# A change to a kernel

A Trainium2 kernel in Tile. Each change is traced through the code before it is run; then its result is given, and at the end why.

## The inputs

From the reference program:

~~~python
kernel_name = 'mk_seq_preln_d2_jaxref_r4_9938b0'
~~~

The reference program's inputs, by name, type and shape:

~~~text
L0_attn_x: float32 [4, 1024, 256]
L0_attn_W_qkv: float32 [256, 768]
L0_attn_W_out: float32 [256, 256]
L0_ffn_gate_w: float32 [256, 8]
L0_ffn_gate_b: float32 [8]
L0_ffn_rw1: float32 [8, 256, 512]
L0_ffn_rb1: float32 [8, 512]
L0_ffn_rw2: float32 [8, 256, 512]
L0_ffn_rb2: float32 [8, 512]
L0_ffn_rw3: float32 [8, 512, 256]
L0_ffn_rb3: float32 [8, 256]
L0_ffn_sw1: float32 [2, 256, 512]
L0_ffn_sb1: float32 [2, 512]
L0_ffn_sw2: float32 [2, 256, 512]
L0_ffn_sb2: float32 [2, 512]
L0_ffn_sw3: float32 [2, 512, 256]
L0_ffn_sb3: float32 [2, 256]
L1_attn_wq: float32 [256, 256]
L1_attn_bq: float32 [256]
L1_attn_wk: float32 [256, 256]
L1_attn_bk: float32 [256]
L1_attn_wv: float32 [256, 256]
L1_attn_bv: float32 [256]
L1_attn_wo: float32 [256, 256]
L1_attn_bo: float32 [256]
L1_attn_gamma: float32 [256]
L1_attn_beta: float32 [256]
L1_ffn_gate_w: float32 [256, 8]
L1_ffn_experts: float32 [8, 256, 256]
~~~

## The kernel

This version passes the check below. Parts that the changes do not touch are left out, as marked.

~~~python
from contextlib import ExitStack
import concourse.bass as bass
import concourse.tile as tile
from concourse import mybir
from concourse._compat import with_exitstack
from concourse.masks import make_identity
F32 = mybir.dt.float32
F32R = mybir.dt.float32r
BF16 = mybir.dt.bfloat16
I32 = mybir.dt.int32
U32 = mybir.dt.uint32
AF = mybir.ActivationFunctionType
ALU = mybir.AluOpType
AX = mybir.AxisListType
PSUM = bass.MemoryType.PSUM
P = 128
D = 256
NB = 4
S = 1024
NT = NB * S // P
UT = 4
UN = UT * P
NU = NT // UT
H = 16
DH = 16
WIN = 64
# ... lines 27 to 29 left out
CAP = S // E
EPS = 1e-5
CLIP = 1e-6
NEG = -1e30
@with_exitstack
def two_layers(
    ctx: ExitStack,
    tc: tile.TileContext,
    x_in: bass.AP,
    w_qkv: bass.AP,
    w_out: bass.AP,
    gate0_w: bass.AP,
    gate0_b: bass.AP,
    rw1: bass.AP,
    rb1: bass.AP,
    rw2: bass.AP,
    rb2: bass.AP,
    rw3: bass.AP,
    rb3: bass.AP,
    sw1: bass.AP,
    sb1: bass.AP,
    sw2: bass.AP,
    sb2: bass.AP,
    sw3: bass.AP,
    sb3: bass.AP,
    wq: bass.AP,
    bq: bass.AP,
    wk: bass.AP,
    bk: bass.AP,
    wv: bass.AP,
    bv: bass.AP,
    wo: bass.AP,
    bo: bass.AP,
    gamma: bass.AP,
    beta: bass.AP,
    gate1_w: bass.AP,
    experts: bass.AP,
    out: bass.AP,
):
    nc = tc.nc
    mm = nc.tensor.matmul
    in_turn = []
    def on_tensor(do, *args, **kw):
        if not in_turn:
            return do(*args, **kw)
        with ExitStack() as behind:
            for ins in in_turn[1:]:
                behind.enter_context(tc.issue_after(ins))
            done = do(*args, **kw)
        in_turn[1:] = [done.ins]
        return done
    def mm_on(*args, **kw):
        return on_tensor(nc.tensor.matmul, *args, **kw)
    def turn_on(*args, **kw):
        return on_tensor(nc.tensor.transpose, *args, **kw)
    const = ctx.enter_context(tc.tile_pool(name="const", bufs=1))
    small = ctx.enter_context(tc.tile_pool(name="small", bufs=3))
    work = ctx.enter_context(tc.tile_pool(name="work", bufs=3))
    banks = ctx.enter_context(ExitStack())
    sets = {}
    def open_banks(**sizes):
        banks.close()
        sets.clear()
        for name, n in sizes.items():
            sets[name] = banks.enter_context(
                tc.tile_pool(name=f"ps_{name}", bufs=n, space=PSUM)
            )
    def open_pairs():
        open_banks(two=3, acc=1, misc=1)
    def two_banks():
        return sets["two"].tile([P, 1024], F32, tag="two", name="two")
    def lone_bank(name: str):
        name = name if name in sets else "one"
        return sets[name].tile([P, 512], F32, tag=name, name=name)
    def bank_pair():
        if "one" in sets:
            return [lone_bank("one") for _ in range(2)]
        two = two_banks()
        return [two[:, :512], two[:, 512:]]
    def acc_bank():
# ... lines 110 to 116 stand in the diff
    turns = []
    x_rows = x_in.rearrange("b s d -> (b s) d")
    out_rows = out.rearrange("b s d -> (b s) d")
    x_t = []
    for i in range(NT):
        xt = const.tile([P, D], F32, tag=f"x{i}", name=f"x{i}")
        nc.sync.dma_start(out=xt, in_=x_rows[i * P : (i + 1) * P, :])
        x_t.append(xt)
    ident = const.tile([P, P], F32, tag="ident", name="ident")
    make_identity(nc, ident)
    eps_t = const.tile([P, 1], F32, tag="eps", name="eps_t")
    nc.vector.memset(eps_t, EPS)
    dsel = const.tile([P, P], F32, tag="dsel", name="dsel")
    nc.gpsimd.memset(dsel, 0.0)
    nc.gpsimd.affine_select(
        out=dsel,
        in_=dsel,
        compare_op=ALU.not_equal,
        fill=1.0,
        base=-DH,
        pattern=[[-32, 4], [0, 32]],
        channel_multiplier=1,
    )
    minus_row = const.tile([P, 1], F32, tag="minus_row", name="minus_row")
    nc.vector.tensor_reduce(minus_row, dsel, AX.X, ALU.max, negate=True)
    mv_all = const.tile([P, NT, 2], F32, tag="mv_all", name="mv_all")
    rstd_all = const.tile([P, NT], F32, tag="rstd_all", name="rstd_all")
    def note(i: int):
        st = small.tile([P, 6], F32, tag="st", name="st")
        nc.vector.bn_stats(st, x_t[i])
        nc.vector.bn_aggr(mv_all[:, i, :], st)
    def roots(i0: int, i1: int):
        std = small.tile([P, NT], F32, tag="std", name="std")
        nc.scalar.activation(std[:, i0:i1], mv_all[:, i0:i1, 1], AF.Sqrt, bias=eps_t)
        nc.vector.reciprocal(rstd_all[:, i0:i1], std[:, i0:i1])
    def normalise(*args, **kw):
        for _ in normalise_steps(*args, **kw):
            pass
    def normalise_steps(
        u: int, xnT, base: int, each=None, into=None, bank=one_bank
    ):
        for j in range(UT):
            i = u * UT + j
            xn = into(i) if into else work.tile([P, D], F32, tag="xn", name="xn")
            nc.vector.tensor_scalar(
                xn, x_t[i], mv_all[:, i, 0:1], rstd_all[:, i : i + 1], ALU.subtract, ALU.mult
            )
            if each is not None:
                each(i, xn)
            tp = bank()
            for kc in range(2):
                nc.tensor.transpose(tp[:, kc * P : (kc + 1) * P], xn[:, kc * P : (kc + 1) * P], ident)
            nc.scalar.copy(
                xnT[:, :, (i - base) * P : (i - base + 1) * P],
                tp[:, : 2 * P].rearrange("p (k t) -> p k t", k=2),
            )
            yield
    with ExitStack() as lc:
# ... lines 175 to 181 stand in the diff
        )
        wqk_t = []
        with tc.tile_pool(name="a0_raw", bufs=1) as rpool:
            for n in range(2):
                w_raw = rpool.tile([P, 2, D], F32, name=f"w_raw{n}")
                nc.scalar.dma_start(
                    out=w_raw,
                    in_=w_qkv[:, n * D : (n + 1) * D].rearrange("(k p) e -> p k e", p=P),
                )
                w_t = wpool.tile([P, 2, D], F32, name=f"wqk_t{n}")
                for kc in range(2):
                    for j in range(2):
                        half = slice(j * P, (j + 1) * P)
                        (nc.vector if j else nc.gpsimd).tensor_copy(
                            w_t[:, kc, half].rearrange("p (r g d) -> p g r d", r=4, d=DH),
                            w_raw[:, kc, half].rearrange("p (g r d) -> p g r d", r=4, d=DH),
                        )
                wqk_t.append(w_t)
        wo_t = wpool.tile([P, 2, D], F32, name="wo0_t")
        nc.scalar.dma_start(out=wo_t, in_=w_out.rearrange("(k p) e -> p k e", p=P))
        behind_f = wpool.tile([P, WIN], F32, name="behind_f")
        nc.gpsimd.memset(behind_f, 0.0)
        for h in range(2):
            rows = slice(WIN * h, WIN * h + WIN)
            nc.gpsimd.affine_select(
                out=behind_f[rows], in_=behind_f[rows], compare_op=ALU.is_ge, fill=1.0,
                base=0, pattern=[[-1, WIN]], channel_multiplier=1,
            )
        behind = wpool.tile([P, 1, WIN], I32, name="behind")
        nc.vector.tensor_copy(behind[:, 0, :], behind_f)
        low_rows = wpool.tile([P, 1], F32, name="low_rows")
        spread = wpool.tile([P, P], F32, name="spread")
        nc.gpsimd.memset(spread, 0.0)
        nc.gpsimd.affine_select(
            out=spread.rearrange("p (r c) -> p r c", r=4)[:, :, :DH],
            in_=spread.rearrange("p (r c) -> p r c", r=4)[:, :, :DH],
            compare_op=ALU.not_equal, fill=1.0,
            base=0, pattern=[[-32, 4], [-1, DH]], channel_multiplier=1,
        )
        nc.vector.tensor_reduce(low_rows, spread, AX.X, ALU.max)
        zeros = spread[:DH]
        nc.vector.memset(zeros, 0.0)
        q_buf, k_buf = [], []
        for n in range(2):
            q = wpool.tile([P, 4, S], F32, name=f"qT{n}")
            nc.vector.memset(q[:, 1::2], 0.0)
            q_buf.append(q)
            k = wpool.tile([P, 4, S], F32, name=f"kT{n}")
            k_buf.append(k)
        vals, mixed, xns = {}, {}, {}
        def centre(u: int):
            for i in range(u * UT, u * UT + UT):
                xns[i] = pool.tile([P, D], F32, tag="xn0", name="xn0", bufs=UT)
                nc.vector.tensor_scalar(
                    xns[i], x_t[i], mv_all[:, i, 0:1], rstd_all[:, i : i + 1],
                    ALU.subtract, ALU.mult,
# ... lines 238 to 244 stand in the diff
        def project(u: int):
            b, uu = divmod(u, S // UN)
            ahead = list(range((u + 1) * UT, (u + 4) * UT)) if u in (1, 4) else []
            def more():
                if ahead:
                    for t in ahead[:2]:
                        note(t)
# ... lines 252 to 259 stand in the diff
                    turn_on(tp[:, kc * P : (kc + 1) * P], xn[:, kc * P : (kc + 1) * P], ident)
                nc.scalar.copy(
# ... lines 262 to 267 stand in the diff
            q, k = q_buf[b % 2], k_buf[b % 2]
            if b < 2 and uu == 0:
                nc.vector.tensor_copy(
                    k[:, 1::2].rearrange("p (g o) s -> p g o s", o=1),
                    minus_row.unsqueeze(1).unsqueeze(1).to_broadcast([P, 2, 1, S]),
                )
            for n in range(2):
                for j in range(2):
                    ps = misc_bank()
                    for kc in range(2):
                        mm_on(
                            ps,
                            lhsT=wqk_t[n][:, kc, j * P : (j + 1) * P],
                            rhs=xnT[:, kc, :],
                            start=(kc == 0),
                            stop=(kc == 1),
                        )
                    if n:
                        nc.vector.tensor_scalar(
                            k[:, 2 * j, cols], ps, low_rows, minus_row, ALU.mult, ALU.add
                        )
                        high = pool.tile([P, UN], F32, tag="high", name="high")
                        nc.scalar.copy(high, ps)
                    else:
                        high = q[:, 2 * j, cols]
                        nc.scalar.activation(high, ps, AF.Copy, scale=DH**-0.5)
                    for r in range(4):
                        nc.sync.dma_start(
                            out=(k if n else q)[32 * r : 32 * r + DH, 2 * j + 1, cols],
                            in_=high[32 * r + DH : 32 * r + 32],
                        )
                        for g in range(2 * j, 2 * j + (1 if b < 2 else 2)) if n == 0 else ():
                            nc.sync.dma_start(
                                out=q[32 * r + DH : 32 * r + DH + 1, g, cols].rearrange(
                                    "o (a c) -> o a c", c=P
                                ),
                                in_=zeros[4 * r : 4 * r + 4],
# ... lines 305 to 336 stand in the diff
            q, k = q_buf[b % 2], k_buf[b % 2]
            scs = [misc_bank() for _ in range(4)]
            for g in range(4):
                for h in range(2):
                    own = t * P + WIN * h
                    for r in range(4):
                        rows = slice(32 * r, 32 * r + 32)
                        out = scs[r][WIN * h : WIN * h + WIN]
                        parts = (
                            [(0, k[rows, g, own - WIN : own + WIN])]
                            if own
                            else [
                                (0, k[rows, g, 0:1].to_broadcast([32, WIN])),
                                (WIN, k[rows, g, :WIN]),
                            ]
                        )
                        for n, (c, keys) in enumerate(parts):
                            mm_on(
                                out[:, g * P + c : g * P + c + keys.shape[-1]],
                                lhsT=q[rows, g, own : own + WIN],
                                rhs=keys,
                                start=(g == 0 and n == 0),
                                stop=(g == 3 and n == len(parts) - 1),
                                skip_group_check=True,
                            )
            tops[i] = small.tile([P, 4, 4], F32, tag="top0", name="top0")
            for r, sc in enumerate(scs):
                by_group = sc.rearrange("p (g o c) -> p g o c", g=4, o=2)
                nc.vector.copy_predicated(
                    by_group[:, :, 1], behind.to_broadcast([P, 4, WIN]), by_group[:, :, 0]
                )
                nc.vector.tensor_reduce(tops[i][:, r, :], by_group[:, :, 1], AX.X, ALU.max)
        def put_maxima(i: int):
            b, t = divmod(i, ST)
            ps = misc_bank()
            turn_on(ps[:H, :P], tops.pop(i).rearrange("p r g -> p (r g)"), ident)
            topT = small.tile([H, P], F32, tag="topT", name="topT")
            nc.vector.tensor_copy(topT, ps[:H, :P])
            for r in range(4):
                nc.sync.dma_start(
                    out=q_buf[b % 2][32 * r + DH : 32 * r + DH + 1, :, t * P : (t + 1) * P],
                    in_=topT[4 * r : 4 * r + 4, :],
                )
        def weigh(i: int):
            b, t = divmod(i, ST)
            q, k = q_buf[b % 2], k_buf[b % 2]
            scs = [misc_bank() for _ in range(4)]
            c = t * P
            for g in range(4):
                for h in range(2):
                    pieces = (
                        [(0, P, c + WIN * h)]
                        if h == 0 or t == 0
                        else [(0, WIN, c - WIN), (WIN, P, c + WIN)]
                    )
                    for n, (c0, c1, key) in enumerate(pieces):
                        for r in range(4):
                            rows = slice(32 * r, 32 * r + 32)
                            mm_on(
                                scs[r][WIN * h : WIN * h + WIN, g * P + c0 : g * P + c1],
                                lhsT=k[rows, g, key : key + WIN],
                                rhs=q[rows, g, c + c0 : c + c1],
                                start=(g == 0 and n == 0),
                                stop=(g == 3 and n == len(pieces) - 1),
                                skip_group_check=True,
                            )
            pt = pool.tile([P, 4, 4, 2, WIN], F32, tag="pT0", name="pT0", bufs=LAG + 2)
            for r, sc in enumerate(scs):
                nc.scalar.activation(
                    pt[:, r], sc.rearrange("p (g o c) -> p g o c", g=4, o=2), AF.Exp
                )
            for ab in range(2):
                heads = pt[:, 2 * ab : 2 * ab + 2].rearrange("p r g o c -> p (r g) o c")
                for h in range(2):
                    rows = slice(WIN * h, WIN * h + WIN)
                    for o in range(2):
                        part = heads[rows, :, o]
                        if o == h:
                            nc.gpsimd.affine_select(
                                out=part, in_=part, compare_op=ALU.is_ge, fill=0.0,
                                base=0, pattern=[[0, 8], [1, WIN]], channel_multiplier=-1,
                            )
                        elif h == 1 and t == 0:
                            nc.gpsimd.memset(part, 0.0)
                        else:
                            nc.gpsimd.affine_select(
                                out=part, in_=part, compare_op=ALU.is_ge, fill=0.0,
                                base=-1, pattern=[[0, 8], [-1, WIN]], channel_multiplier=1,
                            )
            return pt
        def sums(i: int, pt, oT_ps):
            v, w = vals.pop(i), mixed.pop(i)
            for g in range(4):
                for o in range(2):
# ... lines 431 to 437 stand in the diff
                            stop=True,
                            skip_group_check=True,
                        )
        def put_out(i: int, oT):
            ps = misc_bank()
            for g in range(4):
                turn_on(ps[:, g * P : (g + 1) * P], oT[:, g * P : (g + 1) * P], ident)
            by_head = ps.rearrange("p (h c) -> p h c", h=H)
            rec = small.tile([P, H, 1], F32, tag="rec0", name="rec0")
            nc.vector.reciprocal(rec[:, :, 0], by_head[:, :, DH])
            c = pool.tile([P, D], F32, tag="ctx", name="ctx0")
            nc.vector.tensor_tensor(
                c.rearrange("p (h d) -> p h d", h=H),
                by_head[:, :, :DH],
                rec.to_broadcast([P, H, DH]),
                ALU.mult,
            )
            yield
            ps = misc_bank()
            for kc in range(2):
                turn_on(ps[:, kc * P : (kc + 1) * P], c[:, kc * P : (kc + 1) * P], ident)
            cT = pool.tile([P, 2, P], F32, tag="cT", name="cT0")
            nc.scalar.copy(cT.rearrange("p k t -> p (k t)"), ps[:, :D])
            yield
            y_ps = misc_bank()
            for kc in range(2):
                mm_on(y_ps[:, :D], lhsT=cT[:, kc, :], rhs=wo_t[:, kc, :], start=(kc == 0), stop=(kc == 1))
            nc.vector.tensor_tensor(x_t[i], x_t[i], y_ps[:, :D], ALU.add)
            note(i)
        AHEAD = 3
        job, done, middle, late = [], [], [], []
        def more_of(steps: int):
            for _ in range(steps):
                if job and next(job[0], job) is job:
                    job.pop()
        in_turn.append("all")
        for i in range(UT):
            note(i)
        roots(0, UT)
        centre(0)
        for _ in project(0):
            pass
        for i in range(UT, 2 * UT):
            note(i)
        roots(UT, 2 * UT)
        centre(1)
        job.append(project(1))
        for i in range(AHEAD):
            maxima(i)
            more_of(3)
            put_maxima(i)
# ... lines 489 to 523 stand in the diff
        tc.add_manual_dep(
            ins,
            other.name,
            mybir.DependencyInfo(mybir.DependencyClass.Sync, mybir.DependencyReason.DATA),
            reason="pace",
        )
    fc = ctx.enter_context(ExitStack())
    fpool = fc.enter_context(tc.tile_pool(name="f1_w", bufs=1))
    fdram = fc.enter_context(tc.tile_pool(name="f1_d", bufs=1, space=bass.MemoryType.DRAM))
    GB = 2
    GE = GB * E
    TB = S // P
    GT = GB * TB
    gw1 = fpool.tile([P, 2, E], F32, name="gw1")
    nc.sync.dma_start(out=gw1, in_=gate1_w.rearrange("(k p) e -> p k e", p=P))
    expert_no_i = fpool.tile([P, E], I32, name="expert_no_i")
    nc.gpsimd.iota(expert_no_i, pattern=[[1, E]], base=0, channel_multiplier=0)
    expert_no = fpool.tile([P, 1, E], F32, name="expert_no")
    nc.vector.tensor_copy(expert_no[:, 0, :], expert_no_i)
    first_slot = fpool.tile([P, 1, E], F32, name="first_slot")
    nc.vector.tensor_scalar(first_slot, expert_no, float(CAP), -1.0, ALU.mult, ALU.add)
    place1_i = fpool.tile([P, 1], I32, name="place1_i")
    nc.gpsimd.iota(place1_i, pattern=[[0, 1]], base=1, channel_multiplier=1)
    place1 = fpool.tile([P, 1], F32, name="place1")
    nc.vector.tensor_copy(place1, place1_i)
    gates = fpool.tile([P, NT, E], F32, name="gates")
    xn_d = [fdram.tile([S, D], F32, name=f"xn_d{b}") for b in range(NB)]
    y_d = [fdram.tile([E * CAP + 1, D], F32, name=f"y_d{b}") for b in range(NB)]
    rank_d = [fdram.tile([S * E, 1], F32, name=f"rank_d{b}") for b in range(GB)]
    none = fpool.tile([P, S * E // P], F32, name="none")
    nc.gpsimd.memset(none, 0.0)
    for b in range(GB):
        nc.gpsimd.dma_start(out=rank_d[b].rearrange("(p n) o -> p (n o)", p=P), in_=none)
    for b in range(NB):
        nc.gpsimd.dma_start(
            out=y_d[b][E * CAP :, :].rearrange("o (p n) -> (o p) n", p=4), in_=none[:4, :]
        )
    ones1 = fpool.tile([P, P], F32, name="ones1")
    nc.gpsimd.memset(ones1, 1.0)
    ffn0 = ExitStack()
    with ExitStack() as lc:
        wpool = ffn0.enter_context(tc.tile_pool(name="f0_w", bufs=1))
        spool = ffn0.enter_context(tc.tile_pool(name="f0_s", bufs=2))
        pool = ffn0.enter_context(tc.tile_pool(name="f0", bufs=2))
        f0pool = pool
        SPARE = 4
        kept = ExitStack()
        kpool = kept.enter_context(tc.tile_pool(name="f0_k", bufs=1))
        xnT = wpool.tile([P, 2, NT * P], F32, name="xnT_f0")
        dram = fc.enter_context(tc.tile_pool(name="f0_d", bufs=1, space=bass.MemoryType.DRAM))
        NE = E + 2
        BT = 2 * P
        NTILE = 2 * NT + E - 1
        PAIRS = (NTILE - E - 1) // 2
        NBLK = NTILE - PAIRS
        order = []
        for n in range(PAIRS):
            order.append((2 * n, 2, n))
            if (n + 1) * (NBLK - PAIRS) // PAIRS > n * (NBLK - PAIRS) // PAIRS:
                n = PAIRS + n * (NBLK - PAIRS) // PAIRS
                order.append((PAIRS + n, 1, n))
        xs_d = dram.tile([NTILE * P, D], F32, name="xs_d")
        ys_d = dram.tile([NTILE * P, D], F32, name="ys_d")
        gw = wpool.tile([P, 2, E], F32, name="gw")
        nc.sync.dma_start(out=gw, in_=gate0_w.rearrange("(k p) e -> p k e", p=P))
        gb = wpool.tile([P, E], F32, name="gb")
        nc.gpsimd.dma_start(out=gb, in_=gate0_b.partition_broadcast(P))
        sb3_b = wpool.tile([P, D], F32, name="sb3_b")
        for k in range(2):
            t = pool.tile([P, D], F32, tag="yr0", name="sb3_k", bufs=7)
            nc.gpsimd.dma_start(out=t, in_=sb3[k].partition_broadcast(P))
            if k == 0:
                nc.gpsimd.tensor_scalar(sb3_b, t, 0.5, None, ALU.mult)
            else:
                nc.gpsimd.tensor_scalar(t, t, 0.5, None, ALU.mult)
                nc.gpsimd.tensor_tensor(sb3_b, sb3_b, t, ALU.add)
        down_i = wpool.tile([P, E], I32, name="down_i")
        nc.gpsimd.iota(down_i, pattern=[[-1, E]], base=E, channel_multiplier=0)
        down = wpool.tile([P, 1, E], F32, name="down")
        nc.vector.tensor_copy(down[:, 0, :], down_i)
# ... lines 604 to 629 left out
        def gate(u: int):
            ps = one_bank()
            for j in range(UT):
                i = u * UT + j
                for kc in range(2):
                    mm(
                        ps[:, j * E : (j + 1) * E],
                        lhsT=xnT[:, kc, i * P : (i + 1) * P],
# ... lines 638 to 690 left out
        def shared_steps(e: int, weights, u: int):
            w1_t, w2_t, w3_t = weights
            cols = slice(u * UN, (u + 1) * UN)
            glu = f0pool.tile([P, NF, UN], F32, tag="glu", name="glu")
            for f in range(NF):
                ps = two_banks()
                for n, w_t in enumerate((w1_t, w2_t)):
                    for kc in range(2):
                        mm(
                            ps[:, n * 512 : (n + 1) * 512],
                            lhsT=w_t[:, kc, f * P : (f + 1) * P],
                            rhs=xnT[:, kc, cols],
# ... lines 703 to 705 left out
                act = f0pool.tile([P, UN], F32, tag="act", name="act", bufs=3)
                nc.scalar.activation(act, ps[:, :512], AF.Silu, bias=bT[0][:, f, e : e + 1])
                done = nc.vector.scalar_tensor_tensor(
# ... lines 709 to 711 left out
            for jp in range(UT // 2):
                ps = one_bank()
                for jj in range(2):
                    j = 2 * jp + jj
                    for f in range(NF):
                        mm(
                            ps[:, jj * D : (jj + 1) * D],
# ... lines 719 to 723 left out
                for jj in range(2):
                    i = u * UT + 2 * jp + jj
                    done = nc.vector.scalar_tensor_tensor(
                        x_t[i],
                        ps[:, jj * D : (jj + 1) * D],
# ... lines 729 to 749 left out
        for u in range(NU):
            normalise(u, xnT, 0, into=kept_rows)
# ... lines 752 to 767 left out
            if u % 2 == 0:
                shared(E, first, next(due))
# ... lines 770 to 774 left out
        ps = one_bank()
# ... lines 776 to 928 left out
        def up(xbT, ws, nt: int, n: int):
# ... lines 930 to 932 left out
            for f0 in range(0, NF, fs):
                ps = two_banks()
                for m, w_t in enumerate(ws[:2]):
                    for ff in range(fs):
                        f = f0 + ff
                        for kc in range(2):
                            mm_on(
# ... lines 940 to 963 left out
        def down(glu, w3_t, b3_t, t0: int, nt: int):
            ps = one_bank()
            for a in range(nt):
                for f in range(NF):
                    mm_on(
# ... lines 969 to 987 left out
        last = None
        for m, (t0, nt, n) in enumerate(order):
# ... lines 990 to 995 left out
            if last:
                down(*last)
            last = glu, ws[2], b3_t, t0, nt
        down(*last)
# ... lines 1000 to 1003 left out
    def gate_steps(i0: int, i1: int, bank, lag: int):
# ... lines 1005 to 1037 left out
        ps = bank()
        for j, xT in enumerate(xTs):
            for kc in range(2):
                mm_on(
# ... lines 1042 to 1055 left out
    def share_steps(g: int, bank, lag: int):
        mine = gates[:, g * GT : (g + 1) * GT, :]
        by_seq = mine.rearrange("p (b t) e -> p b t e", b=GB)
        for _ in range(8):
# ... lines 1060 to 1064 left out
            mm_on(
# ... lines 1066 to 1109 left out
        ps = bank()
# ... lines 1111 to 1122 left out
    def choose_halves(g: int, bank, chosen, after, pool, parts: int = 2):
# ... lines 1124 to 1147 left out
        last = []
        def behind(do, *args, **kw):
            with ExitStack() as order:
                for ins in last:
                    order.enter_context(tc.issue_after(ins))
                last[:] = [do(*args, **kw).ins]
# ... lines 1154 to 1215 left out
    def turned(xgs, pool):
        ps = one_bank()
        for h, xg in enumerate(xgs):
            for kc in range(2):
                c = (2 * h + kc) * P
                nc.tensor.transpose(ps[:, c : c + P], xg[:, kc * P : (kc + 1) * P], ident)
        xgT = pool.tile([P, 4, P], F32, tag="xgT", name="xgT", bufs=3)
        nc.scalar.copy(xgT.rearrange("p k t -> p (k t)"), ps)
        return xgT
    def experts_on(g: int, xgs, pool, w_all):
# ... lines 1226 to 1245 left out
        last = None
        for m in range(GE // 2 + 1):
            if m < GE // 2:
                xgT = turned(xgs[2 * m : 2 * m + 2], pool)
            if m:
                product(m - 1, last)
            last = xgT
    def half_experts(g: int, part: int, m: int, xgs, pool, w_all):
        slot_gate = chosen[g, part][0]
        with ExitStack() as order:
            if part:
                order.enter_context(tc.issue_after(newest["ranks"]))
            xgT = turned(xgs, pool)
        ps = two_banks()
# ... lines 1260 to 1329 left out
    with ExitStack() as lc:
        wpool = lc.enter_context(tc.tile_pool(name="a1_w", bufs=1, side="right"))
        apool = lc.enter_context(tc.tile_pool(name="a1_e", bufs=2, side="right"))
        dram = lc.enter_context(tc.tile_pool(name="a1_d", bufs=2, space=bass.MemoryType.DRAM))
        HN = S // H
        HU = UN // HN
# ... lines 1336 to 1338 left out
        wv_t = wpool.tile([P, 2, D], F32, name="wv_t")
        nc.sync.dma_start(out=wv_t, in_=wv.rearrange("(k p) e -> p k e", p=P))
        wqk_t = []
        for n, w in enumerate((wq, wk)):
# ... lines 1343 to 1345 left out
            nc.vector.tensor_scalar(
                w_t.rearrange("p k (d c) -> p k d c", c=H),
                w_raw.rearrange("p k (c d) -> p k d c", d=DH),
                1.0 if n else DH**-0.5, None, ALU.mult,
# ... lines 1350 to 1352 left out
        for n, b in enumerate((bq, bk)):
            nc.sync.dma_start(
                out=b_raw[2 * n : 2 * n + 2].rearrange("g (d c) -> g d c", c=H),
                in_=b.rearrange("(c g d) -> g d c", g=2, c=H),
            )
        ps = one_bank()
# ... lines 1359 to 1361 left out
        nc.vector.tensor_scalar(b_col[:, :2], b_col[:, :2], DH**-0.5, None, ALU.mult)
        bv_b = wpool.tile([P, 1, 8, DH], F32, name="bv_b")
        for c2 in range(2):
            nc.sync.dma_start(
                out=bv_b[64 * c2 : 64 * c2 + 64, 0],
                in_=bv.rearrange("(k c d) -> c k d", c=2, d=DH)[c2].partition_broadcast(64),
            )
        HR = 4 * DH
# ... lines 1370 to 1384 left out
        halves, vals, normed = {}, {}, {}
        newest = {}
        def project(u: int):
            xnT = normed[u] = apool.tile([P, 2, UN], F32, tag="xnT", name="xnT_a1", bufs=1)
            for jp in range(UT // 2):
                xns = []
                for i in (u * UT + 2 * jp, u * UT + 2 * jp + 1):
# ... lines 1392 to 1398 left out
                ps = misc_bank()
# ... lines 1400 to 1403 left out
                nc.scalar.copy(
                    xnT[:, :, 2 * jp * P : 2 * (jp + 1) * P],
# ... lines 1406 to 1409 left out
            for n, w_t in enumerate(wqk_t):
                ps = bank_pair()
                for g in range(2):
                    for kc in range(2):
                        mm_on(
                            ps[g],
                            lhsT=w_t[:, kc, g * P : (g + 1) * P],
                            rhs=xnT[:, kc, :],
# ... lines 1418 to 1420 left out
                split = apool.tile([P, 2, 2, UN], F32R, tag="split", name="split")
# ... lines 1422 to 1429 left out
                d = dram.tile([HU, 2, DH, H, HN], F32, tag=f"halves{n}", name=f"halves{n}")
# ... lines 1431 to 1438 left out
        def values(u: int):
            xnT = normed.pop(u)
            v_t = pool.tile([P, HU, 8, 32], F32, tag="v_t", name="v_t")
            nc.gpsimd.memset(v_t.rearrange("p h k c -> p (h k) c")[:, :, DH:], 1.0)
            for hq in range(HU // 4):
                ps = misc_bank()
                for hh in range(4):
                    t0 = (4 * hq + hh) * HN
                    for kc in range(2):
                        for c2 in range(2):
                            mm_on(
                                ps[64 * c2 : 64 * c2 + 64, hh * P : (hh + 1) * P],
                                lhsT=xnT[:, kc, t0 : t0 + HN],
                                rhs=wv_t[:, kc].rearrange("p (k c d) -> p c k d", c=2, d=DH)[:, c2],
# ... lines 1453 to 1455 left out
                nc.vector.tensor_tensor(
                    v_t[:, 4 * hq : 4 * hq + 4, :, :DH],
                    ps.rearrange("p (h k d) -> p h k d", k=8, d=DH),
                    bv_b.to_broadcast([P, 4, 8, DH]),
# ... lines 1460 to 1462 left out
            vals[u] = v_t
        def load(p: int):
            u, i = divmod(p, UT)
            q_st, k_st = q_ring[p % RING].bitcast(F32), k_ring[p % RING].bitcast(F32)
            for hh in range(2):
# ... lines 1468 to 1470 left out
                for m in range(2):
                    row = HR * hh + 2 * DH * m
                    nc.sync.dma_start(out=q_st[row : row + 2 * DH], in_=q_d)
                    for row in (row, row + DH):
                        nc.sync.dma_start(
                            out=k_st[row : row + DH], in_=k_d[DH * m : DH * m + DH]
                        )
        def maxima(p: int, j: int, kk: int, tops):
            q_st, k_st = q_ring[p % RING], k_ring[p % RING]
            if "one" in sets and kk:
# ... lines 1481 to 1484 left out
            for hh in range(2):
                rows = slice(HR * hh, HR * hh + HR)
                mm_on(
# ... lines 1488 to 1493 left out
            if whole:
                last = nc.vector.tensor_reduce(tops[:, :, j, kk], whole[0], AX.X, ALU.max)
            else:
                for hh in range(2):
                    last = nc.vector.tensor_reduce(
                        tops[:, hh, j, kk : kk + 1], sc[hh], AX.X, ALU.max
                    )
            newest["vector"] = last.ins
        def max_rows(p: int, tops):
# ... lines 1503 to 1506 left out
            ps = misc_bank()
# ... lines 1508 to 1523 left out
        def scores(p: int, k: int, rp: int):
# ... lines 1525 to 1527 left out
            for top in range(2):
                for hh in range(2):
                    rows = slice(HR * hh, HR * hh + HR)
                    mm_on(
# ... lines 1532 to 1543 left out
        def sums(p: int, k: int, hh: int, pts, oT_ps):
            n = 2 * p + hh
            for r in range(4):
                newest["tensor"] = mm_on(
                    oT_ps[32 * r : 32 * r + 32, hh * D : (hh + 1) * D],
                    lhsT=vals[n // HU][:, n % HU, k, :],
# ... lines 1550 to 1555 left out
        def put_out(i: int, oT):
            ps = misc_bank()
            for g in range(4):
                turn_on(
                    ps[:, g * P : (g + 1) * P], oT[:, g].rearrange("p h n -> p (h n)"), ident
                )
            by_chunk = ps.rearrange("p (g r c) -> p r g c", g=4, r=4)
            rec = small.tile([P, 4, 4, 1], F32, tag="rec1", name="rec1")
            nc.vector.reciprocal(rec[:, :, :, 0], by_chunk[:, :, :, DH])
            c = pool.tile([P, D], F32, tag="ctx", name="ctx")
            nc.vector.tensor_tensor(
                c.rearrange("p (r g d) -> p r g d", r=4, g=4),
                by_chunk[:, :, :, :DH],
                rec.to_broadcast([P, 4, 4, DH]),
                ALU.mult,
            )
            yield 1
            yield 0
            ps = misc_bank()
            for kc in range(2):
                turn_on(ps[:, kc * P : (kc + 1) * P], c[:, kc * P : (kc + 1) * P], ident)
            cT = pool.tile([P, 2, P], F32, tag="cT", name="cT")
            nc.scalar.copy(cT.rearrange("p k t -> p (k t)"), ps[:, :D])
            yield 1
            yield 0
            y_ps = misc_bank()
            for kc in range(2):
                mm_on(y_ps[:, :D], lhsT=cT[:, kc, :], rhs=wo_t[:, kc, :], start=(kc == 0), stop=(kc == 1))
            y = pool.tile([P, D], F32, tag="y", name="y", bufs=5)
            nc.vector.tensor_scalar(
                y, x_t[i], mv_all[:, i, 0:1], rstd_all[:, i : i + 1], ALU.subtract, ALU.mult
            )
            nc.gpsimd.tensor_tensor(y, y, bo_b, ALU.add)
            nc.vector.tensor_tensor(y, y, y_ps[:, :D], ALU.add)
            ys.append(y)
            yield 1
            if i in TOGETHER:
                tail = finish(i + 1 - len(ys), list(ys))
                ys.clear()
                between.append(tail)
        def finish(i0: int, ys):
# ... lines 1597 to 1626 left out
            gating.append(gate_steps(i0, i0 + n, misc_bank, 2 if lag else 0))
            if i0 + n == GT:
                gating.append(share_steps(0, misc_bank, 2))
                gating.append(then(lambda: sort.append(
                    choose_steps(0, misc_bank, chosen, chose)
# ... lines 1632 to 1658 left out
        AHEAD = 12
        KT = 8
        outs, projects, between, gating, sort, aside = [], [], [], [], [], []
        def step(jobs) -> int:
            while jobs:
                did = next(jobs[0], None)
                if did is not None:
                    return did
                jobs.pop(0)
# ... lines 1668 to 1680 left out
        def maxima_step(m: int, kk: int):
# ... lines 1682 to 1687 left out
            if j == KT - 1 and kk == 1:
                if "one" in sets:
                    noted.append(p)
                else:
                    max_rows(p, top_parts.pop(p))
# ... lines 1693 to 1705 left out
        def take(lag: int):
            while len(landing) > lag:
                i, k, yr = landing.pop(0)
# ... lines 1709 to 1729 left out
        def stacks():
# ... lines 1731 to 1739 left out
            for m in range(AHEAD):
# ... lines 1741 to 1749 left out
        for u in range(NU - SPARE, NU):
            for done in shared_steps(E + 1, second, u):
# ... lines 1752 to 1754 left out
                for _ in range(0 if n <= 3 else 2 if n % 3 else 1):
                    fetch(*next(to_fetch), done)
                if n > 1:
                    next(beside, None)
                if n > 12:
                    next(beside, None)
# ... lines 1761 to 1784 left out
        before, oT_ps = None, None
        open_banks(one=5, two=1, acc=1)
        in_turn.append("all")
        for s in range(NP * KT + 1):
# ... lines 1789 to 1799 left out
            if k == 1:
                oT_ps = acc_bank()
# ... lines 1802 to 1804 left out
            for half in range(2 if p < NP else 0):
                pts.append(scores(p, k, half))
                maxima_step(s + AHEAD, half)
            for half in range(2 if s else 0):
                sums(*divmod(s - 1, KT), half, before, oT_ps)
            for n in due:
                max_rows(n, top_parts.pop(n))
# ... lines 1812 to 1814 left out
            if k == 0 and s:
                oT = work.tile([P, 4, 2, HN], F32, tag="oT", name="oT1", bufs=2)
                nc.scalar.copy(
                    oT.rearrange("p g h n -> p h g n"),
                    oT_ps.rearrange("p (h g n) -> p h g n", h=2, g=4),
                )
                outs.append(put_out(p - 1, oT))
# ... lines 1822 to 1827 left out
    with ExitStack() as lc:
# ... lines 1829 to 1863 left out
        for _ in range(4):
            next(choose)
        experts_on(0, xgs0, pool, w_all)
        for _ in range(8):
            next(choose)
        src_row = sources(read_ranks(), GT)
        rest = iter([(b, t) for b in range(GB) for t in range(TB)])
        def some_back(n: int):
            with tc.issue_after(newest["rows"]):
                for _ in range(n):
                    b, t = next(rest)
# ... lines 1875 to 1894 left out
        while not ready:
            next(choose)
# ... lines 1897 to 1899 left out
        for m in range(0, E, 2):
# ... lines 1901 to 1903 left out
            next(choose)
# ... lines 1905 to 1950 left out
def kernel(**inputs):
# ... lines 1952 to 1958 left out
    for name in _INS:
        a = _np.ascontiguousarray(inputs[name])
        arrays[f"in_{name}_dram"] = a
        args.append(nc.dram_tensor(f"in_{name}_dram", a.shape, _mybir.dt.from_np(a.dtype), kind="ExternalInput").ap())
    for i, (shape, dtype) in enumerate(_OUTS):
        dt = _mybir.dt.from_np(_np.dtype(dtype))
        args.append(nc.dram_tensor(f"out_{i}_dram", shape, dt, kind="ExternalOutput").ap())
# ... lines 1966 to 1970 left out
~~~

## The check

Each version is built for the chip and then run in the instruction-level simulator with its race detector on. The run must end, and the outputs must be finite and agree with the reference within bounds. A version can fail by a data race, a semaphore race, a deadlock, NaN or inf, wrong values, a read of memory that it has not written, or a refusal by the build. The simulator fills memory that was never written with NaN and refuses most reads of bytes that still belong to an earlier tile. Tile gives a tile its slot at its first write; tiles of one tag take their slots in the order in which the code first writes them, while other ready work may be reordered; a deadlock over slots is found when the kernel is built. The race detector takes semaphore waits and drains, with what follows from them, as order. Queue order serves between TensorE's matmuls and transposes, except in the row-tile case below; on another engine it does not order a compute instruction's write after an earlier compute instruction's read, whatever the distance. It also counts as data races, when nothing orders them, two engines on one PSUM bank and 32-partition quadrant, reads included; two matmuls from different row tiles of one tiling mode into one bank and quadrant; and two Pool instructions in which different Q7 cores both read or both write the same 16 partitions, the cores being counted from each operand's start partition. A wait on an engine's compute instruction covers its earlier compute instructions. Most reads of SBUF or PSUM bytes last written under another tensor's name are refused, padding included.

## Change 1, to the kernel above

~~~diff
--- before.py
+++ after.py
@@ -110,7 +110,7 @@
         return lone_bank("acc")
     def misc_bank():
         return lone_bank("misc")
-    open_banks(one=8)
+    open_banks(one=7, acc=1)
     def one_bank():
         turns.append(0)
         return acc_bank() if len(turns) % 2 else misc_bank()
@@ -175,7 +175,7 @@
         wpool = lc.enter_context(tc.tile_pool(name="a0_w", bufs=1))
         pool = lc.enter_context(tc.tile_pool(name="a0", bufs=2))
         ST = S // P
-        LAG = 1
+        LAG = 2
         wv_t = wpool.tile([P, 2, D], F32, name="wv0_t")
         nc.scalar.dma_start(
             out=wv_t, in_=w_qkv[:, 2 * D :].rearrange("(k p) e -> p k e", p=P)
@@ -238,7 +238,7 @@
                 )
         def mixed_of(i: int):
             if i not in mixed:
-                mixed[i] = pool.tile([P, H, 32], F32, tag="w0", name="w0", bufs=11)
+                mixed[i] = pool.tile([P, H, DH + 1], F32, tag="w0", name="w0", bufs=13)
                 if i % ST == 0:
                     nc.gpsimd.memset(mixed[i][WIN:], 0.0)
             return mixed[i]
@@ -252,8 +252,8 @@
                     del ahead[:2]
                     if not ahead:
                         roots((u + 1) * UT, (u + 4) * UT)
-            xnT = pool.tile([P, 2, UN], F32, tag="xnT", name="xnT_a0", bufs=1)
-            for j in range(UT):
+            xnT = pool.tile([P, 2, UN], F32, tag="xnT", name="xnT_a0")
+            def turned(j: int):
                 xn = xns.pop(u * UT + j)
                 tp = misc_bank()
                 for kc in range(2):
@@ -262,6 +262,31 @@
                     xnT[:, :, j * P : (j + 1) * P],
                     tp[:, : 2 * P].rearrange("p (k t) -> p k t", k=2),
                 )
+            def valued(j: int):
+                i = u * UT + j
+                ps = misc_bank()
+                for kc in range(2):
+                    mm_on(
+                        ps[:, :D],
+                        lhsT=xnT[:, kc, j * P : (j + 1) * P],
+                        rhs=wv_t[:, kc, :],
+                        start=(kc == 0),
+                        stop=(kc == 1),
+                    )
+                v = pool.tile([P, H, DH + 1], F32, tag="v0", name="v0", bufs=12)
+                nc.gpsimd.memset(v[:, :, DH:], 1.0)
+                nc.vector.tensor_copy(
+                    v[:, :, :DH], ps[:, :D].rearrange("p (h d) -> p h d", d=DH)
+                )
+                vals[i] = v
+                nc.sync.dma_start(out=mixed_of(i)[:WIN], in_=v[:WIN])
+                if (i + 1) % ST:
+                    nc.sync.dma_start(out=mixed_of(i + 1)[WIN:], in_=v[WIN:])
+            for j in range(UT + 1):
+                if j < UT:
+                    turned(j)
+                if j:
+                    valued(j - 1)
                 more()
                 yield
             cols = slice(uu * UN, (uu + 1) * UN)
@@ -305,32 +330,6 @@
                             )
                     more()
                     yield
-            for jp in range(UT // 2):
-                ps = misc_bank()
-                for jj in range(2):
-                    j = 2 * jp + jj
-                    for kc in range(2):
-                        mm_on(
-                            ps[:, jj * D : (jj + 1) * D],
-                            lhsT=xnT[:, kc, j * P : (j + 1) * P],
-                            rhs=wv_t[:, kc, :],
-                            start=(kc == 0),
-                            stop=(kc == 1),
-                        )
-                for jj in range(2):
-                    i = u * UT + 2 * jp + jj
-                    v = pool.tile([P, H, 32], F32, tag="v0", name="v0", bufs=10)
-                    nc.gpsimd.memset(v[:, :, DH:], 1.0)
-                    nc.vector.tensor_copy(
-                        v[:, :, :DH],
-                        ps[:, jj * D : (jj + 1) * D].rearrange("p (h d) -> p h d", d=DH),
-                    )
-                    vals[i] = v
-                    nc.sync.dma_start(out=mixed_of(i)[:WIN], in_=v[:WIN])
-                    if (i + 1) % ST:
-                        nc.sync.dma_start(out=mixed_of(i + 1)[WIN:], in_=v[WIN:])
-                more()
-                yield
         tops = {}
         def maxima(i: int):
             b, t = divmod(i, ST)
@@ -431,7 +430,7 @@
                     for r in range(4):
                         c = g * P + o * WIN
                         mm_on(
-                            oT_ps[32 * r : 32 * r + 32, c : c + WIN],
+                            oT_ps[32 * r : 32 * r + DH + 1, c : c + WIN],
                             lhsT=(v if o else w)[:, 4 * g + r, :],
                             rhs=pt[:, r, g, o, :],
                             start=True,
@@ -489,35 +488,37 @@
         more_of(99)
         centre(2)
         pts, oTs = {}, {}
+        oT_ps = acc_bank()
+        nc.vector.memset(oT_ps, 0.0)
         for i in range(NT + LAG + 3):
             last, m = i - LAG, i + AHEAD
             if i % UT == 0 and i // UT + 2 < NU:
                 more_of(99)
                 job.append(project(i // UT + 2))
+            steps = ((1, 1, 1), (1, 1, 1), (1, 1, 0), (1, 0, 0))[i % UT]
             if i < NT:
                 pts[i] = weigh(i)
+            if late:
+                next(late.pop(), None)
+            more_of(steps[0])
             if m < NT:
                 maxima(m)
+            if AHEAD <= m - 1 < NT:
+                put_maxima(m - 1)
+            if last - 1 in oTs:
+                middle.append(put_out(last - 1, oTs.pop(last - 1)))
+                next(middle[0])
+            more_of(steps[1])
             if 0 <= last < NT:
-                oT_ps = acc_bank()
                 sums(last, pts.pop(last), oT_ps)
                 oTs[last] = work.tile([P, 512], F32, tag="oT", name="oT0", bufs=2)
                 nc.scalar.copy(oTs[last], oT_ps)
+            more_of(steps[2])
             if middle:
                 next(middle[0])
                 late.append(middle.pop())
-            more_of(1)
-            if AHEAD <= m - 1 < NT:
-                put_maxima(m - 1)
             if i % UT == 3 and i // UT + 3 < NU:
                 centre(i // UT + 3)
-            if last - 1 in oTs:
-                middle.append(put_out(last - 1, oTs.pop(last - 1)))
-                next(middle[0])
-            more_of(1)
-            if late:
-                next(late.pop(), None)
-            more_of((1, 1, 0, 0)[i % UT])
         in_turn.clear()
         open_pairs()
     def paced(ins, other):
~~~

### Trace

1. The hunks in order.
- a. PSUM: `one=8` becomes `one=7, acc=1`; `acc_bank()` gets its own pool.
- b. `LAG` goes from 1 to 2: `pT0` bufs 3 to 4, loop length 36 to 37.
- c. `w0`: `[P, H, 32]` to `[P, H, 17]`, bufs 11 to 13.
- d. `xnT_a0`: bufs 1 to the pool's 2; the transposes move into `turned`.
- e. New `valued`: one misc bank per tile, `v0` of `[P, H, 17]` with bufs 12, interleaved with `turned`; the first loop yields 5 times.
- f. The old value block (2 yields) is removed.
- g. The output of `sums` is 17 partitions from `32 * r`.
- h. One persistent `oT_ps`, zeroed by VectorE.
- i. The main loop is reordered, with new `more_of` pacing.

2. Space. Banks: 7 + 1 = 8. SBUF bytes per partition: `v0` 10×2048 = 20480 becomes 12×1088 = 13056; `w0` 11×2048 = 22528 becomes 13×1088 = 14144; `pT0` gains 4·4·2·64·4 = 8192; `xnT` gains 4096. The net is −7424 − 8384 + 12288 = −3520, so the total shrinks.

3. Pacing. `project` now yields 5 + 4 = 9 times. The prologue `more_of(3)` × 3 gives 9 and `more_of(99)` finishes the job. In the loop the steps per group are 3, 3, 2, 1. With i0 = 4(u−2):
- i0: turned 0; turned 1 + valued 0; turned 2 + valued 1.
- i0+1: turned 3 + valued 2; valued 3; (n0, j0).
- i0+2: (n0, j1), (n1, j0).
- i0+3: (n1, j1).
Does `maxima` meet unprojected keys? `maxima(4u)` runs at i = 4u−3, after i0+3 = 4u−5. It does not.

4. Are the q and k buffers overwritten early? `project(4)` (b=2, buffer 0) starts at i=8, its first q write is at i=9, and `weigh(7)`, the last reader of batch 0, is at i=7. `project(6)` starts at i=16, after `weigh(15)`. `put_maxima(m-1)` for tile i+2 follows that tile's projection, and precedes its `weigh` by two trips. The `b < 2 and uu == 0` fill still follows the first loop, in front of the k DMAs.

5. `v0` slots, 12. The prologue writes v0..v7. `sums(last)` with last = i−2 frees one per trip from i=2.
- i=0: v8, v9, 10 live. i=1: v10, v11, 12 live.
- i=2, 3: v0 and v1 freed, 10 live.
- i=4: `steps[1]` writes v12 (11), `sums(2)` frees (10), v13 (11).
- i=5: v14 (12), v15 at `steps[1]` would be the 13th if it stood there.
That count is checked against step 3: at i0+1, v14 is at `steps[0]` and v15 at `steps[1]`, both before `sums(3)`. Live before v15: v3..v14 = 12 tiles. v15 needs a 13th slot, freed only by `sums(3)`.

6. Does that wait close a cycle? v15 is first written by `nc.gpsimd.memset(v[:, :, DH:], 1.0)` and a VectorE copy. `sums(3)` is TensorE work chained by `issue_after` behind valued's matmuls, and those need only a misc bank and `xnT`, not v15. `sums(3)` needs `pt` 3 (from i=3), v3, w3, and `oT_ps` freed by the ScalarE copy of tile 2. None of these waits on v15. A tile gets its slot at its first write, so the scheduler holds v15's writers until `sums(3)` ends. Their bank stays held meanwhile, and `sums` asks for no bank. No cycle arises. The same shape recurs at i=9, 13, 17, 21.

7. `w0` slots, 13. `valued(i)` touches w_i and w_{i+1} unless (i+1) % 8 = 0. The prologue gives w0..w7, and i=0, 1 give up to w12: 13 live, which fits exactly. At i=4, w2..w13 are 12, then w3..w14. At i=5, valued(14) adds w15: w3..w15 = 13, and valued(15) adds none. At i=13, w11..w23 = 13. At i=9, valued(18) adds w19: w7..w19 = 13, and valued(19) needs w20 before `sums(7)`. This is again a wait on `sums`, by a sync DMA, and `sums(7)` depends on no later DMA. It resolves as in step 6.

8. `pT0`: `weigh(i)` writes before `sums(i-2)`, so 3 are live of 4. `oT0` (2): oT(last) is written after `put_out(last-1)` has issued its transposes. `xn0` (4): `centre(u+1)` at i0+3 follows `turned(3)` at i0+1. `top0` (3): `maxima(m)` then `put_maxima(m-1)`, 2 live.

9. Misc banks, 7. `weigh` takes 4, released by the Exp activations. The `late` step takes 1, `more_of` up to 2 (`tp`, `ps`), `maxima` 4. Each bank's reader depends on earlier TensorE work, apart from valued's copy in step 6. While that bank is held, the next TensorE work is `sums`. No bank is carried across a yield: `put_out` consumes each `ps` before yielding.

10. `sums` operands. `lhsT` is `[128, 17]` in fp32 at offset 68·h bytes, which is element aligned. The output is 17 partitions starting at 0, 32, 64 or 96, a column tile, and all use the same row tile. The Trainium skill, "PSUM — Partial Sum Buffer", states that a first-flagged matmul clears written-bits only and overwrites its own elements. With `start=True` on every matmul, each trip overwrites rows 32r..32r+16 for all 512 columns (g 0..3, o 0..1) and nothing accumulates.

11. Who writes rows 32r+17..32r+31? `nc.scalar.copy(oTs[last], oT_ps)` reads all 128 partitions. `nc.vector.memset(oT_ps, 0.0)` writes them under the same tile, in fp32, before the first `sums`, and the same skill page says the uncovered bytes keep their data. They stay 0, so no NaN enters the transposes. `put_out` uses columns `:DH` and `DH` of each 32, and column 16 comes from the ones in `v[:, :, DH:]`. For i % 8 = 0, `memset(mixed[i][WIN:], 0.0)` covers all 17 columns.

12. Races on `oT_ps`. It is one tile with TensorE writes, ScalarE reads and one VectorE write. Tile tracks the write after the previous copy's read and serializes engines on a bank. The `acc` pool holds no other tile before `open_pairs()`.

13. The tail. last = 31 at i=33. `put_out(31)` starts at i=34 with step 1, takes step 2 later in that trip, and step 3 at i=35 ≤ 36. `note(i)` in step 3 overwrites `mv_all[:, i]` only after `centre` has used it. The `ahead` notes of `project(1)` (tiles 8..19) end within 6 of the 9 `more()` calls, before `centre(2)`. Those of `project(4)` (tiles 20..31) end at i=9, before `centre(5)` at i=11.

14. Weighing. No unwritten read, space excess or wrong index was found. The two over-full tags, `v0` and `w0`, wait on a `sums` that does not depend on them. That wait is the main residual risk of a build-time deadlock. The riskiest new access is the full-bank copy of `oT_ps`, closed by `nc.vector.memset(oT_ps, 0.0)`. The forecast is a pass.

Verdict before the run: it passes the check (chance of passing: 72 in 100).

### Result

The version passed the check. It also gave the right result on a Trainium2 chip.

## Why change 1 passed

A near version read memory that it had not written, or went out of bounds:

~~~text
RuntimeError: Attempt to read data for psum tensor one_1082 (id: 77) accessed memory that's potentially conflicting with
  - one_945 (line 103, id: 69)
~~~

From that version to this one:

~~~diff
--- before.py
+++ after.py
@@ -111,5 +111,5 @@
     def misc_bank():
         return lone_bank("misc")
-    open_banks(one=8)
+    open_banks(one=7, acc=1)
     def one_bank():
         turns.append(0)
@@ -489,4 +489,6 @@
         centre(2)
         pts, oTs = {}, {}
+        oT_ps = acc_bank()
+        nc.vector.memset(oT_ps, 0.0)
         for i in range(NT + LAG + 3):
             last, m = i - LAG, i + AHEAD
@@ -509,5 +511,4 @@
             more_of(steps[1])
             if 0 <= last < NT:
-                oT_ps = acc_bank()
                 sums(last, pts.pop(last), oT_ps)
                 oTs[last] = work.tile([P, 512], F32, tag="oT", name="oT0", bufs=2)
~~~

The exposed access is `nc.scalar.copy(oTs[last], oT_ps)`. It reads all 128 partitions, while `sums` now writes only `32 * r : 32 * r + DH + 1`: 4 × 17 = 68 rows, with 60 that no matmul touches. Before the change `lhsT` had 32 columns and the four matmuls covered all 128 rows.

The near version took `oT_ps = acc_bank()` on each trip. With `open_banks(one=8)`, `lone_bank` falls back to the tag `one`, so every trip got a new tile in a recycled bank. The message has `one_1082` reading bytes that belong to `one_945`; likely these are `oT_ps` with its 60 rows and an earlier `misc_bank()` tile, though the message does not name the instruction. The deciding rule is the check's: most reads of bytes last written under another tensor's name are refused.

This version allocates `oT_ps` once and runs `nc.vector.memset(oT_ps, 0.0)` over the whole bank, under the name that is later read. The Trainium skill, "PSUM — Partial Sum Buffer", states that a first-flagged matmul clears written-bits and leaves the bytes it does not write as they were, so the zeros last through all 32 calls of `sums`, each with `start=True`. The chip run gave the right result. The near version on a chip: not run.

The trace in hindsight. Step 11 decided the case: it asked who writes rows 32r+17..32r+31 and closed on `nc.vector.memset(oT_ps, 0.0)`, the line that the near version lacks. The counts hold when redone: net SBUF −3520 bytes, 9 yields, a 13th `v0` tile at i=5, a 14th `w0` tile at i=9, the last `put_out` step at i=35. The result settles the doubt left open in step 14: those over-full tags wait on `sums` and the build found no deadlock. Steps 6 and 7 rested on the scheduler placing `sums` ahead of the waiting writers, and step 12 on Tile's tracking of `oT_ps`; no printed kernel line shows either.

To carry over. When a change narrows the partitions that a matmul writes into a PSUM tile, check every later read of that tile for the rows now left out, and find the instruction that writes them under the same tile before the first read. A tile allocated anew on each trip needs that cover on each trip.
